# A change to a kernel

A Trainium2 kernel in raw Bass. Each change is traced through the code before it is run; then its result is given, and at the end why.

## The inputs

From the reference program:

~~~python
kernel_name = 'mk_adj_resnorm_d4_adj_64_10cda7'
~~~

The reference program's inputs, by name, type and shape:

~~~text
x: float32 [4096, 64]
adj: float32 [4096, 4096]
L0_gnn_weight: float32 [4, 64, 64]
L1_gnn_W_gat: float32 [64, 64]
L1_gnn_a_gat: float32 [128, 1]
L1_gnn_w_ih_e: float32 [192, 128]
L1_gnn_w_hh_e: float32 [192, 64]
L1_gnn_b_ih_e: float32 [192]
L1_gnn_b_hh_e: float32 [192]
L1_gnn_w_ih_n: float32 [192, 64]
L1_gnn_w_hh_n: float32 [192, 64]
L1_gnn_b_ih_n: float32 [192]
L1_gnn_b_hh_n: float32 [192]
L2_gnn_weight: float32 [64, 64]
L2_gnn_bias: float32 [64]
L3_gnn_weight: float32 [64, 64]
L3_gnn_bias: float32 [64]
~~~

## The kernel

This version passes the check below. Parts that the changes do not touch are left out, as marked.

~~~python
from contextlib import ExitStack
import numpy as np
import concourse.bass as bass
from concourse import mybir
ALU = mybir.AluOpType
ACT = mybir.ActivationFunctionType
AX_X = mybir.AxisListType.X
F32 = mybir.dt.float32
BF16 = mybir.dt.bfloat16
I16 = mybir.dt.int16
U8 = mybir.dt.uint8
P = 128
N = 4096
F = 64
NB = N // P
QC = 1024
NQ = N // QC
GB = 4
NS = NB // GB
HALF = 512
CB = QC // P
RING = 4
SLOTS = NQ * NS
# ... lines 24 to 29 left out
CODE_SCALE = 2.0 ** 27
# ... lines 31 to 33 left out
DIST_SCALE = 2.0 ** -2
TINY_PROD = 2.0 ** -64
TINY_GAP = 1.55e-5
TINY_SIZE = 2.0 ** -60
FAR = 2.0 ** 40
def adjacency_stack(nc, adjT, x, xT, cheb_w, gatWT, gat_a2, wieT, wheT, bie, bhe, winT, whnT, bin_, bhn,
# ... lines 40 to 43 left out
    with ctx:
        def sb(name, shape, dt=F32):
            return ctx.enter_context(nc.sbuf_tensor(name, shape, dt))
        def sem(name):
            return ctx.enter_context(nc.semaphore(name))
        ps = ctx.enter_context(nc.psum_tensor("ps", [P, 8, HALF], F32))
        WORK = 26 * 1024
        ring = sb("ring", [P, RING, GB, QC])
        X = sb("X", [P, NB, F])
        Y = sb("Y", [P, NB, F])
        room_f = sb("room_f", [P, CB, F])
        stage_words = sb("stage_words", [P, 2 * GB * P])
        turn_in = sb("turn_in", [P, QC])
# ... lines 57 to 59 left out
        stats = sb("stats", [P, 10, NB])
        work = sb("work", [P, WORK])
        ident = sb("ident", [P, P])
# ... lines 63 to 86 left out
        at = [0]
        def carve(words, reset=None):
            if reset is not None:
                at[0] = reset
            a = at[0]
            at[0] += words
            assert at[0] <= WORK, at[0]
            return work[:, a:a + words]
        T1 = carve(NB * F, 0).rearrange("p (b f) -> p b f", f=F)
# ... lines 96 to 108 left out
        more_words = carve(2 * 2 * QC // 2, 0)
        less_words = carve(2 * 2 * QC // 2)
# ... lines 111 to 148 stand in the diff
        rooms = [fold_odd[:, 4 * i:4 * i + 4, :].rearrange("p i c -> p (i c)").rearrange("p (b f) -> p b f", f=F)
# ... lines 150 to 170 left out
        units, off_units, own_units = [], [], []
# ... lines 172 to 192 left out
        for u in off_units:
            u.offs = u.place
            u.quad = u.place // GB
# ... lines 196 to 211 stand in the diff
            products_end.append(n - 1)
# ... lines 213 to 218 left out
        L2_TILES = [(Q, s) for part in ((0, 1, 2, 3), (4, 5), (6, 7)) for Q in (0, 1) for s in part]
# ... lines 220 to 225 stand in the diff
        block = ctx.enter_context(nc.Block())
# ... lines 227 to 249 left out
        turn_read = sem("turn_read")
# ... lines 251 to 258 stand in the diff
        rows_read = sem("rows_read")
# ... lines 260 to 278 left out
        exps_made = sem("exps_made")
# ... lines 280 to 288 stand in the diff
        support_read = sem("support_read")
        code_loaded = [sem(f"code_loaded{r}") for r in range(4)]
        decay_used = sem("decay_used")
# ... lines 292 to 294 left out
        sum2_copied = sem("sum2_copied")
        sum2_turned = sem("sum2_turned")
        sum2_read = sem("sum2_read")
# ... lines 298 to 310 stand in the diff
# ... lines 311 to 317 left out
        weighted = sem("weighted")
# ... lines 319 to 322 left out
        sums_cleared = sem("sums_cleared")
# ... lines 324 to 328 left out
        moved_kept = sem("moved_kept")
# ... lines 330 to 345 left out
# ... lines 346 to 351 stand in the diff
                self.t = t
                self.p, rest = divmod(t, SLOTS)
# ... lines 354 to 395 left out
        def _(sp):
# ... lines 397 to 442 left out
            def load_strip(quad):
                J, I = units[quad_ends[quad]].J, units[quad_ends[quad]].I
# ... lines 445 to 471 left out
        def _(pool):
            steps = [0]
            def step(ins):
                steps[0] += 1
                ins.then_inc(pool_steps, 1)
                pool.wait_ge(pool_steps, steps[0])
# ... lines 478 to 506 left out
            for i in range(SLOTS):
                pool.wait_ge(code_loaded[i % RING], (i // RING + 1) * 16)
                if i >= 2:
# ... lines 510 to 527 stand in the diff
                    pool.wait_ge(edges_in[0][u.place // 2 % 2], (u.place // 4 + 1) * 16)
                else:
                    pool.wait_ge(edges_in[1][u.place % 2], (u.place // 2 + 1) * 16)
                nc.gpsimd.tensor_tensor(u.edges, u.edges, u.angle, ALU.mult).then_inc(weighted, 1)
        @block.tensor
        def _(pe):
            def first(n):
# ... lines 535 to 736 left out
            def decayed(i):
# ... lines 738 to 761 left out
                mm.then_inc(decay_used, 1)
            def fold_sums(Q):
                pe.wait_ge(sum2_copied, 2 * (Q + 1))
                for c in range(CB):
# ... lines 766 to 771 stand in the diff
# ... lines 772 to 780 left out
# ... lines 781 to 807 stand in the diff
                    cols = slice(u.I * QC + h * HALF, u.I * QC + (h + 1) * HALF)
                    mm = nc.tensor.matmul(ps[:, u.banks + h, :], UT[:, u.rows * P:(u.rows + 1) * P], VT[:, cols],
                                          start=True, stop=True)
# ... lines 811 to 817 stand in the diff
                    mm = nc.tensor.matmul(ps[:, u.banks + h, :], signs_w[:, u.rows * P:(u.rows + 1) * P],
                                          signs_m[:, cols], start=False, stop=True, skip_group_check=True)
                mm.then_inc(far_added, 1)
# ... lines 821 to 826 stand in the diff
                                          start=True, stop=True)
                mm.then_inc(moved_made, 1)
            def turn_g(u, h):
                if h == 0:
# ... lines 831 to 836 stand in the diff
                mm.then_inc(g_turned, 1)
            def gather(u):
                pe.wait_ge(weighted, u.n + 1)
# ... lines 840 to 846 left out
            def mirror_products(quad, c):
                u = units[quad_ends[quad]]
                if c == 0:
# ... lines 850 to 853 left out
                    else:
                        pe.wait_ge(moved_kept, NQ)
                for t in range(2):
                    mm = nc.tensor.matmul(ps[t * F:(t + 1) * F, 7, 0:2 * P], points[:, u.I * CB + c, :],
                                          folded[quad % 2][c // 4][:, c % 4, t * 2 * P:(t + 1) * 2 * P],
# ... lines 859 to 872 stand in the diff
                if unit_at(n + 1):
                    distances(units[n + 1])
                if off_at(n - 2):
                    turn_g(units[n - 2], 1)
                if unit_at(n - 2):
                    gather(units[n - 2])
                for quad, c in products[n]:
# ... lines 880 to 887 stand in the diff
            for n in range(NQ):
                for j in range(GB):
                    for h in range(2):
                        cols = slice(n * HALF + j * P, n * HALF + (j + 1) * P)
# ... lines 892 to 900 left out
        def split_act(act):
            for t in range(NQ + 2):
                for m in range(3):
                    n = t - m
                    if 0 <= n < NQ:
# ... lines 906 to 910 left out
# ... lines 911 to 919 stand in the diff
# ... lines 920 to 976 left out
# ... lines 977 to 983 stand in the diff
            def copy_sums(n):
# ... lines 985 to 987 left out
                nc.scalar.activation(weighted_in[:, HALF:QC], ps[:, 1, :], ACT.Copy).then_inc(sums_copied[1], 1)
# ... lines 989 to 999 left out
            def read_hidden(n, blocks):
                if n:
                    act.wait_ge(layer1_sum, n)
                for c in blocks:
# ... lines 1004 to 1006 left out
                    nc.scalar.activation(hid[:, c, :, 2 * F:4 * F], halves[:, :, 2 * F:4 * F], ACT.Copy).then_inc(
                        hid_read, 1)
            def new_state(n):
# ... lines 1010 to 1016 stand in the diff
# ... lines 1017 to 1019 left out
                nc.scalar.activation(h2T, ps[:, 4, :], ACT.Copy).then_inc(h2T_copied, 1)
# ... lines 1021 to 1066 left out
            def make_decays(i):
# ... lines 1068 to 1071 left out
                nc.scalar.activation(decay[i % 2][:, 0:blocks, :].rearrange("p k (h c) -> p k h c", h=2),
                                     code_in[:, i % RING, :, 0:blocks, :].rearrange("p h k c -> p k h c"), ACT.Copy,
                                     scale=128.0).then_inc(decay_act, 1)
            def copy_sums2(Q):
                act.wait_ge(decay_used, ends_at(Q) + 1)
                if Q:
                    act.wait_ge(sum2_turned, Q)
# ... lines 1079 to 1084 stand in the diff
            exps(3)
# ... lines 1086 to 1096 left out
            part2(2, 2)
# ... lines 1098 to 1103 stand in the diff
            read_supports(3)
# ... lines 1105 to 1107 left out
            make_decays(13)
# ... lines 1109 to 1139 stand in the diff
                    act.wait_ge(sum_made, v.n + 1)
                    nc.scalar.activation(v.angle, v.angle, ACT.Ln, bias=1.0, scale=2.0 / DIST_SCALE).then_inc(
                        angle_made, 1)
                u = unit_at(n)
                if u:
# ... lines 1145 to 1152 left out
                    nc.scalar.activation(u.angle, u.log, ACT.Exp, scale=0.5).then_inc(root_made, 1)
                if unit_at(n + 1):
# ... lines 1155 to 1160 stand in the diff
                for c in range(CB):
                    b = n * CB + c
                    ins = nc.scalar.activation(Y[:, b, :], ps[:, 2 * n + c // GB, c % GB * P + F:(c % GB + 1) * P],
# ... lines 1164 to 1217 left out
        def _(dve):
            V = nc.vector
            def steps_on(s, base=0):
                n = [0]
                def step(ins):
                    n[0] += 1
# ... lines 1224 to 1235 stand in the diff
                step(V.tensor_scalar(stats[:, 1, blocks], stats[:, 0, blocks], 1.0 / F, None, ALU.mult))
                step(V.tensor_tensor(rows, rows, stats[:, 1, blocks].unsqueeze(2).broadcast_to([P, CB, F]),
                                     ALU.subtract))
# ... lines 1239 to 1258 stand in the diff
                for p in range(3):
# ... lines 1260 to 1293 left out
            def read_turned(n):
# ... lines 1295 to 1308 left out
                if last.p == 1:
                    dve.wait_ge(counts_turned, n - NQ + 1)
                    V.tensor_copy(degrees[:, last.blocks, :],
# ... lines 1312 to 1318 stand in the diff
                if rows_added[0]:
                    dve.wait_ge(row_added, rows_added[0])
                if a.p == 0 and a.s == 0:
                    ins = V.tensor_copy(row_sum[:, a.q, :], edges)
# ... lines 1323 to 1367 left out
            for a in tiles:
# ... lines 1369 to 1382 left out
                if a.s == 1 and a.turn:
# ... lines 1384 to 1390 stand in the diff
# ... lines 1391 to 1403 left out
            def gate_step(n, first):
                count = [first]
                def step(ins):
                    count[0] += 1
# ... lines 1408 to 1419 stand in the diff
                if n:
                    dve.wait_ge(hid_ready, n * CB)
                V.tensor_copy(weighted_in[:, 0:HALF], ps[:, 0, :]).then_inc(sums_copied[0], 1)
                V.tensor_copy(turn_in[:, 0:HALF], ps[:, 2, :]).then_inc(sums_copied[0], 1)
# ... lines 1424 to 1477 left out
            def end_gate(n):
                step = gate_step(n, 24)
                blocks = slice(n * CB, (n + 1) * CB)
# ... lines 1481 to 1504 stand in the diff
                V.tensor_tensor(Y[:, blocks, :], Y[:, blocks, :],
                                stats[:, 5, blocks].unsqueeze(2).broadcast_to(wide), ALU.mult).then_inc(normed[1], 1)
# ... lines 1507 to 1513 left out
            for q in range(NQ):
                for m in range(PAIRS):
# ... lines 1516 to 1542 left out
# ... lines 1543 to 1553 stand in the diff
# ... lines 1554 to 1569 left out
            def copy_sums2(Q):
                dve.wait_ge(decay_used, ends_at(Q) + 1)
                if Q:
                    dve.wait_ge(sum2_turned, Q)
# ... lines 1574 to 1579 stand in the diff
                V.tensor_tensor(Y[:, blocks, :], ps[:, 2 * Q, :].rearrange("p (c f) -> p c f", f=F), Y[:, blocks, :],
                                ALU.add).then_inc(sum2_read, 1)
# ... lines 1582 to 1595 stand in the diff
# ... lines 1596 to 1599 left out
# ... lines 1600 to 1608 stand in the diff
            make_decays(13)
# ... lines 1610 to 1651 stand in the diff
                                       ALU.max, ALU.mult).then_inc(prod_made, 1)
# ... lines 1653 to 1679 left out
            def keep_moved(n):
                dve.wait_ge(moved_made, n + 1)
                V.tensor_copy(x_moved[:, n * CB:(n + 1) * CB, :].rearrange("p c f -> p (c f)"),
                              ps[:, 7, :]).then_inc(moved_kept, 1)
            def make_points(n):
# ... lines 1685 to 1688 left out
                V.tensor_copy(points[:, blocks, F - 1:F], U[:, blocks, U_E:U_E + 1]).then_inc(points_made, 1)
            def make_scales():
                step = steps_on(scale_steps)
                step(V.tensor_scalar(kx, edge_sum[:], 1e-8, None, ALU.max))
# ... lines 1693 to 1708 stand in the diff
                    add_direct(v)
                if n - 1 in products_end[:-1]:
                    quad = products_end.index(n - 1)
# ... lines 1712 to 1720 left out
                if u:
                    dve.wait_ge(root_made, u.n + 1)
                    dve.wait_ge(far_added, u.n + 1)
                    V.scalar_tensor_tensor(u.angle, ps[:, u.banks:u.banks + 2, :].rearrange("p h c -> p (h c)"), 0.0,
# ... lines 1725 to 1734 stand in the diff
# ... lines 1735 to 1857 left out
~~~

## The check

Each version is built for the chip and then run in the instruction-level simulator with its race detector on. The run must end, and the outputs must be finite and agree with the reference within bounds. A version can fail by a data race, a semaphore race, a deadlock, NaN or inf, wrong values, a read of memory that it has not written, or a refusal by the build. The simulator fills memory that was never written with NaN and refuses most reads of bytes that still belong to an earlier tile.

## Change 1, to the kernel above

~~~diff
--- before.py
+++ after.py
@@ -111,38 +111,40 @@
         negs_words = carve(2 * 2 * QC)
         more, less = (w.bitcast(BF16).rearrange("p (t k c) -> p t k c", t=2, k=2) for w in (more_words, less_words))
         negs = negs_words.rearrange("p (t k c) -> p t k c", t=2, k=2)
+        parts2 = carve(NB * 3 * F // 2).bitcast(BF16).rearrange("p (b n) -> p b n", n=3 * F)
         hid = carve(CB * 8 * F).rearrange("p (c g n) -> p c g n", c=CB, g=2)
-        parts, parts2 = (carve(NB * 3 * F // 2).bitcast(BF16).rearrange("p (b n) -> p b n", n=3 * F) for _ in range(2))
+        parts = carve(NB * 3 * F // 2).bitcast(BF16).rearrange("p (b n) -> p b n", n=3 * F)
         weighted_in = carve(QC)
         hT = carve(QC)[0:F + 1, :]
         h2T = carve(HALF)
         own = carve(GB * P).rearrange("p (k c) -> p k c", k=GB)
+        shares = carve(CB * P).rearrange("p (c n f) -> p c n f", c=CB, n=2)
+        small = carve(16 * 2 * CB).rearrange("p (i c n) -> p i c n", i=16, c=CB)
         gate_words = carve(CB * 2 * F)
         gate = gate_words.rearrange("p (c g f) -> p c g f", c=CB, g=2)
-        square_room = gate_words[:, 0:CB * F].rearrange("p (c f) -> p c f", f=F)
-        shares = carve(CB * P).rearrange("p (c n f) -> p c n f", c=CB, n=2)
-        small = carve(16 * 2 * CB).rearrange("p (i c n) -> p i c n", i=16, c=CB)
         code_in = negs_words.bitcast(U8).rearrange("p (r h k c) -> p r h k c", r=4, h=2, k=GB)
         decay = [w.bitcast(I16).rearrange("p (k c) -> p k c", k=GB) for w in (more_words, less_words)]
         support = room_f
+        square_rooms = [None, gate_words[:, 0:CB * F].rearrange("p (c f) -> p c f", f=F), room_f[:]]
         MOVE = 96
-        U_COLS = MOVE + 5
+        U_COLS = 128
         KD = F + 5
         ROWS = 96
-        dist_region = carve(N, 0)
+        fold_hi = carve(4 * HALF, 0).rearrange("p (i c) -> p i c", c=HALF)
+        aggT = carve(N // 2)
+        angles = carve(3 * QC).rearrange("p (u c) -> p u c", u=3)
+        fold_odd = carve(8 * HALF).rearrange("p (i c) -> p i c", c=HALF)
+        assert at[0] == 11 * QC
+        U = carve(NB * U_COLS).rearrange("p (b f) -> p b f", f=U_COLS)
+        U_E, U_POS, U_NEG, U_B, U_A = range(F, F + 5)
+        dist_region = carve(N)
         UT = dist_region[0:ROWS, :]
         signs_w = dist_region[MOVE:MOVE + 3, 0:N // 2].bitcast(BF16)
         signs_m = dist_region[MOVE:MOVE + 3, N // 2:N].bitcast(BF16)
         VT = carve(N)[0:ROWS, :]
-        aggT = carve(N // 2)
-        logs = [turn_in[:], stage_words[:], carve(QC)]
-        angles = carve(3 * QC).rearrange("p (u c) -> p u c", u=3)
-        U = carve(NB * U_COLS).rearrange("p (b f) -> p b f", f=U_COLS)
-        U_E, U_POS, U_NEG, U_B, U_A = range(F, F + 5)
+        logs = [stage_words[:], carve(QC), turn_in[:]]
         kc, kx = stats[:, 4, :], stats[:, 6, :]
         fold_lo = Y[:].rearrange("p b f -> p (b f)").rearrange("p (i c) -> p i c", c=HALF)
-        fold_hi = carve(4 * HALF).rearrange("p (i c) -> p i c", c=HALF)
-        fold_odd = carve(8 * HALF).rearrange("p (i c) -> p i c", c=HALF)
         folded = [(fold_odd[:, 0:4, :], fold_odd[:, 4:8, :]), (fold_lo, fold_hi)]
         x_moved = carve(NB * F).rearrange("p (b f) -> p b f", f=F)
         points = ring[:, 1, 2:4, :].rearrange("p k c -> p (k c)").rearrange("p (b f) -> p b f", f=F)
@@ -196,16 +198,19 @@
             u.cols = slice(u.place % GB * P, (u.place % GB + 1) * P)
         quad_ends = [u.n for u in off_units if u.place % GB == GB - 1]
         LAST_PERIOD = UNITS + 3
+        COPIED = (1, 2, 3, 5)
+        MOVED_AT = (1, 2, 3, 9)
+        ROWS_AT = 4
         POINTS_AT = [1, 8, 11]
         products = [[] for _ in range(LAST_PERIOD)]
         products_end = []
         n = 0
         for quad, end in enumerate(quad_ends):
-            n = max(n, end + 3)
+            n = max(n, end + 3, MOVED_AT[-1] + 2)
             left = list(range(CB))
             while left:
                 turns = sum(units[i].off for i in (n - 1, n - 2) if i < UNITS)
-                room = len(left) if end == quad_ends[-1] else 2 if turns == 2 else 1
+                room = len(left) if end == quad_ends[-1] else 2 if turns == 2 or quad == 0 else 1
                 products[n] += [(quad, c) for c in left[:room]]
                 left = left[room:]
                 n += 1
@@ -220,6 +225,10 @@
         L2_TILES += [(Q, s) for Q in (2, 3) for s in range(NS)]
         def ends_at(Q):
             return L2_TILES.index((Q, NS - 1))
+        SUM_AT, READ_AT, SPREAD_AT = (15, 17, 25), (17, 19, 27), (18, 20, 28)
+        TURN_AT, OUT_AT = (22, 23, 31), (24, 25)
+        GROUPS = ((0, 1), (2,), (3,))
+        ROOT_AT, SCALE_AT = (21, 29), (22, 30)
         ACT_ONLY = 8
         def dve_decays(i):
             return max(i - ACT_ONLY, 0)
@@ -251,8 +260,8 @@
         counts_copied = sem("counts_copied")
         counts_turned = sem("counts_turned")
         counts_read = sem("counts_read")
-        norm_steps = [sem(f"norm_steps{l}") for l in range(3)]
-        norm_root = [sem(f"norm_root{l}") for l in range(3)]
+        norm0_steps = sem("norm0_steps")
+        root0_made = sem("root0_made")
         normed = [sem(f"normed{l}") for l in range(3)]
         out_stored = sem("out_stored")
         rows_turned = sem("rows_turned")
@@ -280,9 +289,11 @@
         new_raw = sem("new_raw")
         new_made = sem("new_made")
         layer1_sum = sem("layer1_sum")
-        norm1_steps = sem("norm1_steps")
-        var1_made = sem("var1_made")
+        row_steps = [None] + [sem(f"row_steps{l}") for l in (1, 2)]
+        var_made = [None] + [sem(f"var_made{l}") for l in (1, 2)]
         root1_made = sem("root1_made")
+        root2_made = sem("root2_made")
+        scale2_steps = sem("scale2_steps")
         h2T_ready = sem("h2T_ready")
         h2T_copied = sem("h2T_copied")
         support_ready = sem("support_ready")
@@ -298,13 +309,12 @@
         bias_added = sem("bias_added")
         ext_steps = sem("ext_steps")
         ext_ready = sem("ext_ready")
-        rows_made = sem("rows_made")
-        rows_cleared = sem("rows_cleared")
         uv_ready = sem("uv_ready")
         ut_copied = sem("ut_copied")
         vt_copied = sem("vt_copied")
         vt_tail_copied = sem("vt_tail_copied")
         signs_copied = sem("signs_copied")
+        last_signs_copied = sem("last_signs_copied")
         dist_ready = sem("dist_ready")
         raised = sem("raised")
         far_added = sem("far_added")
@@ -346,6 +356,7 @@
         rows_out = sem("rows_out")
         N_PUTS = 20
         GATE_STEPS = 25
+        SCALE2_STEPS = 18
         NORM_SUMS = 5
         class Tile:
             def __init__(self, t):
@@ -510,18 +521,14 @@
                     pool.wait_ge(decay_used, i - 1)
                 nc.gpsimd.tensor_scalar(decay[i % 2][:, 3, :].rearrange("p (h c) -> p h c", h=2),
                                         code_in[:, i % RING, :, 3, :], 128.0, None, ALU.mult).then_inc(decay_pool, 1)
-            pool.wait_ge(decay_used, SLOTS)
-            nc.gpsimd.memset(UT[F:ROWS, :], 0.0).then_inc(rows_cleared, 1)
-            nc.gpsimd.memset(VT[F:ROWS, :], 0.0).then_inc(rows_cleared, 1)
-            pool.wait_ge(norm_steps[2], NQ * NORM_SUMS + 1)
-            for n in range(NQ):
-                cols = slice(n * QC, (n + 1) * QC)
-                pool.wait_ge(ut_copied, n + 1)
+            for h in range(2):
+                cols = slice(3 * QC + h * HALF, 3 * QC + (h + 1) * HALF)
+                pool.wait_ge(ut_copied, 4 + h)
                 nc.gpsimd.tensor_scalar(signs_w[:, cols], UT[F:F + 3, cols], -FAR / DIST_SCALE, None,
-                                        ALU.mult).then_inc(signs_copied, 1)
-                pool.wait_ge(vt_tail_copied, n + 1)
-                nc.gpsimd.tensor_copy(signs_m[:, cols], VT[F:F + 3, cols]).then_inc(signs_copied, 1)
-            pool.wait_ge(signs_copied, 2 * NQ)
+                                        ALU.mult).then_inc(last_signs_copied, 1)
+                pool.wait_ge(vt_tail_copied, 4 + h)
+                nc.gpsimd.tensor_copy(signs_m[:, cols], VT[F:F + 3, cols]).then_inc(last_signs_copied, 1)
+            pool.wait_ge(last_signs_copied, 4)
             for u in units:
                 pool.wait_ge(g_made, u.n + 1)
                 if u.off:
@@ -766,6 +773,25 @@
                     mm = nc.tensor.matmul(ps[:, 2 * Q, c * F:(c + 1) * F], turn_in[:, c * P:(c + 1) * P], fold[:],
                                           start=True, stop=True)
                 mm.then_inc(sum2_turned, 1)
+            def turn_nodes(n):
+                pe.wait_ge(ext_ready, n + 1)
+                for c in range(CB):
+                    mm = nc.tensor.transpose(ps[:, 2 * n + c // 4, (c % 4) * P:(c % 4 + 1) * P], U[:, n * CB + c, :],
+                                             ident[:])
+                mm.then_inc(uv_ready, 1)
+            def wait_for_copies(n):
+                pe.wait_ge(ut_copied, n)
+                pe.wait_ge(vt_copied, n)
+                pe.wait_ge(vt_tail_copied, n)
+            def turn_last_nodes(h):
+                if h == 0:
+                    pe.wait_ge(ext_ready, NQ)
+                    pe.wait_ge(moved_kept, NQ - 1)
+                else:
+                    wait_for_copies(4)
+                for c in range(GB):
+                    mm = nc.tensor.transpose(ps[:, 7, c * P:(c + 1) * P], U[:, 3 * CB + h * GB + c, :], ident[:])
+                mm.then_inc(uv_ready, 1)
             turn_h(3)
             score(3)
             decayed(0)
@@ -781,27 +807,13 @@
             supports(3)
             for i in range(12, SLOTS):
                 decayed(i)
-                for Q in range(NQ - 1):
-                    if i == ends_at(Q) + 2:
-                        fold_sums(Q)
-            fold_sums(NQ - 1)
-            pe.wait_ge(sum2_read, NQ)
-            def turn_nodes(n):
-                pe.wait_ge(ext_ready, n + 1)
-                if n >= 2:
-                    pe.wait_ge(ut_copied, n - 1)
-                    pe.wait_ge(vt_copied, n - 1)
-                    pe.wait_ge(vt_tail_copied, n - 1)
-                for c in range(CB):
-                    bank = 4 + 2 * (n % 2) + c // 4
-                    mm = nc.tensor.transpose(ps[0:U_COLS, bank, (c % 4) * P:(c % 4 + 1) * P], U[:, n * CB + c, :],
-                                             ident[:])
-                mm.then_inc(uv_ready, 1)
+                if i in SUM_AT:
+                    fold_sums(SUM_AT.index(i))
+                if i in TURN_AT:
+                    turn_nodes(TURN_AT.index(i))
             def distances(u):
-                if u.n == 0:
-                    pe.wait_ge(ut_copied, u.I + 1)
-                    pe.wait_ge(vt_copied, u.I + 1)
-                    pe.wait_ge(vt_tail_copied, u.I + 1)
+                if u.first:
+                    wait_for_copies(COPIED[u.I])
                 if u.n >= 2:
                     pe.wait_ge(sum_made, u.n - 1)
                 for h in range(2):
@@ -811,7 +823,9 @@
                 mm.then_inc(dist_ready, 1)
             def push_apart(u):
                 if u.first:
-                    pe.wait_ge(signs_copied, 2 * (u.I + 1))
+                    pe.wait_ge(signs_copied, 2 * min(u.I + 1, 3))
+                if u.first and u.I == 3:
+                    pe.wait_ge(last_signs_copied, 4)
                 pe.wait_ge(prod_made, u.n + 1)
                 for h in range(2):
                     cols = slice(u.I * QC + h * HALF, u.I * QC + (h + 1) * HALF)
@@ -821,6 +835,10 @@
             def move_x(n):
                 if n:
                     pe.wait_ge(moved_kept, n)
+                else:
+                    pe.wait_ge(sum2_copied, 2 * NQ)
+                if n >= 2:
+                    wait_for_copies(COPIED[n])
                 for c in range(CB):
                     b = n * CB + c
                     mm = nc.tensor.matmul(ps[:, 7, c * F:(c + 1) * F], UT[0:F, b * P:(b + 1) * P], w3_sb[:],
@@ -831,6 +849,8 @@
                     pe.wait_ge(g_made, u.n + 1)
                 if u.offs or h:
                     pe.wait_ge(mirror_weighted, 2 * u.offs + h)
+                else:
+                    pe.wait_ge(sum2_read, NQ)
                 for c in range(GB):
                     mm = nc.tensor.transpose(ps[:, 6, c * P:(c + 1) * P],
                                              u.angle[:, (h * GB + c) * P:(h * GB + c + 1) * P], ident[:])
@@ -859,14 +879,8 @@
                                           start=c == 0, stop=c == CB - 1)
                 if c == CB - 1:
                     mm.then_inc(mirrored, 1)
-            turn_nodes(0)
-            turn_nodes(1)
             distances(units[0])
-            turn_nodes(2)
-            turn_nodes(3)
-            pe.wait_ge(ut_copied, NQ)
-            pe.wait_ge(vt_copied, NQ)
-            pe.wait_ge(vt_tail_copied, NQ)
+            fold_sums(NQ - 1)
             for n in range(LAST_PERIOD):
                 if unit_at(n):
                     push_apart(units[n])
@@ -880,8 +894,10 @@
                     mirror_products(quad, c)
                 if off_at(n - 1):
                     turn_g(units[n - 1], 0)
-                if 1 <= n < 1 + NQ:
-                    move_x(n - 1)
+                if n in MOVED_AT:
+                    move_x(MOVED_AT.index(n))
+                if n in (5, 7):
+                    turn_last_nodes((n - 5) // 2)
             pe.wait_ge(sum_made, UNITS)
             pe.wait_ge(direct_added, len(ends))
             pe.wait_ge(mirror_added, len(quad_ends))
@@ -911,9 +927,9 @@
                         rest = (Y if m else X)[:, blocks, :]
                         nc.scalar.activation(parts[:, blocks, m * F:(m + 1) * F], rest, ACT.Copy).then_inc(
                             part_made[0][m], 1)
-        def norm_act(act, l):
-            act.wait_ge(norm_steps[l], NQ * NORM_SUMS + 1)
-            nc.scalar.activation(stats[:, 4, :], stats[:, 3, :], ACT.Sqrt).then_inc(norm_root[l], 1)
+        def norm_act(act):
+            act.wait_ge(norm0_steps, NQ * NORM_SUMS + 1)
+            nc.scalar.activation(stats[:, 4, :], stats[:, 3, :], ACT.Sqrt).then_inc(root0_made, 1)
         @block.scalar
         def _(act):
             def put(dst, src):
@@ -977,7 +993,7 @@
             copy_product(act, turns0 - 1)
             for u in range(2):
                 act.wait_ge(codes_stored[u], SLOTS * 16)
-            norm_act(act, 0)
+            norm_act(act)
             act.wait_ge(rows_turned, 1)
             split_act(act)
             act.preload_act_table_set("exp_and_others")
@@ -1010,7 +1026,7 @@
                 act.wait_ge(new_raw, n + 1)
                 nc.scalar.activation(gate[:], gate[:], ACT.Tanh).then_inc(new_made, 1)
             def root1(n):
-                act.wait_ge(var1_made, n + 1)
+                act.wait_ge(var_made[1], n + 1)
                 blocks = slice(n * CB, (n + 1) * CB)
                 nc.scalar.activation(stats[:, 4, blocks], stats[:, 3, blocks], ACT.Sqrt).then_inc(root1_made, 1)
             def copy_rows(n):
@@ -1079,6 +1095,24 @@
                 else:
                     act.wait_ge(hid_ready, NB)
                 nc.scalar.activation(turn_in[:, HALF:QC], ps[:, 2 * Q + 1, :], ACT.Copy).then_inc(sum2_copied, 1)
+            def root2(g):
+                quarters_in = GROUPS[g]
+                blocks = slice(quarters_in[0] * CB, (quarters_in[-1] + 1) * CB)
+                act.wait_ge(var_made[2], quarters_in[-1] + 1)
+                nc.scalar.activation(stats[:, 4, blocks], stats[:, 3, blocks], ACT.Ln).then_inc(root2_made, 1)
+                act.wait_ge(root2_made, 2 * g + 1)
+                nc.scalar.activation(stats[:, 5, blocks], stats[:, 4, blocks], ACT.Exp, scale=-0.5).then_inc(
+                    root2_made, 1)
+            def copy_nodes(n):
+                act.wait_ge(uv_ready, n + 1)
+                cols = slice(n * QC, (n + 1) * QC)
+                banks = ps[:, 2 * n:2 * n + 2, :].rearrange("p h c -> p (h c)")
+                nc.scalar.activation(UT[:, cols], banks[0:ROWS], ACT.Copy, scale=-2.0 * DIST_SCALE).then_inc(
+                    ut_copied, 1)
+                nc.scalar.activation(VT[F:ROWS, cols], banks[MOVE:U_COLS], ACT.Copy).then_inc(vt_tail_copied, 1)
+                nc.scalar.activation(signs_w[:, cols], banks[F:F + 3], ACT.Copy, scale=2.0 * FAR).then_inc(
+                    signs_copied, 1)
+                nc.scalar.activation(signs_m[:, cols], banks[MOVE:MOVE + 3], ACT.Copy).then_inc(signs_copied, 1)
             copy_sums(3)
             copy_h(3)
             make_decays(0)
@@ -1098,6 +1132,7 @@
             make_decays(4)
             make_decays(5)
             root1(3)
+            act.preload_act_table_set("natural_log_exp_and_others")
             for i in range(6, 12):
                 make_decays(i)
             copy_rows(3)
@@ -1109,31 +1144,27 @@
             part2(3, 2)
             for i in range(14, SLOTS):
                 make_decays(i)
-                for Q in range(NQ - 1):
-                    if i == ends_at(Q) + 2:
-                        copy_sums2(Q)
+                if i in SUM_AT:
+                    copy_sums2(SUM_AT.index(i))
+                if i in ROOT_AT:
+                    root2(ROOT_AT.index(i))
+                if i in OUT_AT:
+                    copy_nodes(OUT_AT.index(i))
             copy_sums2(NQ - 1)
-            norm_act(act, 2)
-            act.preload_act_table_set("natural_log_exp_and_others")
-            def copy_nodes(n):
-                act.wait_ge(uv_ready, n + 1)
-                act.wait_ge(rows_cleared, 2)
-                cols = slice(n * QC, (n + 1) * QC)
-                banks = ps[:, 4 + 2 * (n % 2):6 + 2 * (n % 2), :]
-                nc.scalar.activation(UT[0:KD, cols], banks[0:KD], ACT.Copy, scale=-2.0 * DIST_SCALE).then_inc(
+            def copy_last_nodes(h):
+                act.wait_ge(uv_ready, 4 + h)
+                cols = slice(3 * QC + h * HALF, 3 * QC + (h + 1) * HALF)
+                nc.scalar.activation(UT[:, cols], ps[0:ROWS, 7, :], ACT.Copy, scale=-2.0 * DIST_SCALE).then_inc(
                     ut_copied, 1)
-                nc.scalar.activation(VT[F:KD, cols], banks[MOVE:U_COLS], ACT.Copy).then_inc(vt_tail_copied, 1)
+                nc.scalar.activation(VT[F:ROWS, cols], ps[MOVE:U_COLS, 7, :], ACT.Copy).then_inc(vt_tail_copied, 1)
             def raise_dist(u):
                 act.wait_ge(dist_ready, u.n + 1)
                 if u.n >= 3:
                     act.wait_ge(g_made, u.n - 2)
                 nc.scalar.activation(u.log, ps[:, u.banks:u.banks + 2, :].rearrange("p h c -> p (h c)"),
                                      ACT.Relu, bias=DIST_SCALE, scale=1.0).then_inc(raised, 1)
-            copy_nodes(0)
-            copy_nodes(1)
             raise_dist(units[0])
             copy_nodes(2)
-            copy_nodes(3)
             for n in range(LAST_PERIOD):
                 v = unit_at(n - 1)
                 if v:
@@ -1155,6 +1186,10 @@
                     raise_dist(units[n + 1])
                 if u:
                     nc.scalar.activation(u.log, u.log, ACT.Exp, scale=-0.5).then_inc(inv_made, 1)
+                if n == 3:
+                    root2(2)
+                if n in (6, 8):
+                    copy_last_nodes((n - 6) // 2)
             def scale_sums(n):
                 act.wait_ge(sums_read, n + 1)
                 act.wait_ge(scales_made, 1)
@@ -1224,12 +1259,12 @@
                     ins.then_inc(s, 1)
                     dve.wait_ge(s, base + n[0])
                 return step
-            def norm_sums(l, n, squares):
+            def norm_sums(n, squares):
                 count = [0]
                 def step(ins):
                     count[0] += 1
-                    ins.then_inc(norm_steps[l], 1)
-                    dve.wait_ge(norm_steps[l], (n - 1) * NORM_SUMS + count[0])
+                    ins.then_inc(norm0_steps, 1)
+                    dve.wait_ge(norm0_steps, (n - 1) * NORM_SUMS + count[0])
                 blocks = bass.ds((n - 1) * CB, CB)
                 rows = Y[:, blocks, :]
                 step(V.tensor_reduce(stats[:, 0, blocks], rows, AX_X, ALU.add))
@@ -1239,20 +1274,20 @@
                 step(V.tensor_tensor(squares, rows, rows, ALU.mult))
                 step(V.tensor_reduce(stats[:, 2, blocks], squares, AX_X, ALU.add))
                 assert count[0] == NORM_SUMS
-            def norm_scale(l):
-                step = steps_on(norm_steps[l], NQ * NORM_SUMS)
+            def norm_scale():
+                step = steps_on(norm0_steps, NQ * NORM_SUMS)
                 step(V.tensor_scalar(stats[:, 3, :], stats[:, 2, :], 1.0 / F, EPS, ALU.mult, ALU.add))
-                dve.wait_ge(norm_root[l], 1)
+                dve.wait_ge(root0_made, 1)
                 step(V.reciprocal(stats[:, 5, :], stats[:, 4, :]))
             def norm_rows(l, n):
                 blocks = slice(n * CB, (n + 1) * CB)
                 V.tensor_tensor(X[:, blocks, :], Y[:, blocks, :],
                                 stats[:, 5, blocks].unsqueeze(2).broadcast_to([P, CB, F]),
                                 ALU.mult).then_inc(normed[l], 1)
-            def norm(l):
-                norm_scale(l)
+            def norm():
+                norm_scale()
                 for n in range(NQ):
-                    norm_rows(l, n)
+                    norm_rows(0, n)
             def make_weights():
                 dve.wait_ge(consts_in, N_PUTS * 16)
                 dve.wait_ge(consts_made, 1)
@@ -1312,7 +1347,7 @@
                                   ps[:, 2, 0:2 * CB].rearrange("p (c n) -> p c n", n=2)).then_inc(counts_read, 1)
                 if last.p == 2:
                     dve.wait_ge(turn_read, n + 1)
-                    norm_sums(0, last.q + 1, T1[:, last.blocks, :])
+                    norm_sums(last.q + 1, T1[:, last.blocks, :])
             rows_added = [0]
             def add_rows(a, k):
                 edges = a.room[:, k, :]
@@ -1384,7 +1419,7 @@
                     read_turned(a.turn - 1)
             copy_product_dve(turns0 - 1)
             read_turned(turns0 - 1)
-            norm(0)
+            norm()
             dve.wait_ge(rows_turned, 1)
             V.tensor_copy(edge_sum[:], ps[:, 2, 0:NB]).then_inc(rows_read, 1)
             def split():
@@ -1408,12 +1443,12 @@
                     ins.then_inc(gate_steps, 1)
                     dve.wait_ge(gate_steps, n * GATE_STEPS + count[0])
                 return step
-            def norm1_step(n, first):
+            def row_step(l, n, first):
                 count = [first]
                 def step(ins):
                     count[0] += 1
-                    ins.then_inc(norm1_steps, 1)
-                    dve.wait_ge(norm1_steps, n * 6 + count[0])
+                    ins.then_inc(row_steps[l], 1)
+                    dve.wait_ge(row_steps[l], n * (7 - l) + count[0])
                 return step
             def copy_sums(n):
                 dve.wait_ge(pair_used, (n + 1) * PAIRS + 2)
@@ -1481,24 +1516,23 @@
                 step(V.tensor_tensor(gate[:, :, 0, :], gate[:, :, 0, :], diag[:, blocks].unsqueeze(2).broadcast_to(wide),
                                      ALU.mult))
                 V.tensor_tensor(Y[:, blocks, :], gate[:, :, 0, :], X[:, blocks, :], ALU.add).then_inc(layer1_sum, 1)
-            def centre_rows(n):
-                step = norm1_step(n, 0)
+            def centre_rows(l, n):
+                step = row_step(l, n, 0)
                 blocks = slice(n * CB, (n + 1) * CB)
-                dve.wait_ge(layer1_sum, n + 1)
+                dve.wait_ge(layer1_sum if l == 1 else bias_added, n + 1)
                 step(V.tensor_reduce(stats[:, 0, blocks], Y[:, blocks, :], AX_X, ALU.add))
                 step(V.tensor_scalar(stats[:, 1, blocks], stats[:, 0, blocks], 1.0 / F, None, ALU.mult))
                 step(V.tensor_tensor(Y[:, blocks, :], Y[:, blocks, :],
                                      stats[:, 1, blocks].unsqueeze(2).broadcast_to(wide), ALU.subtract))
-            def row_spread(n):
-                step = norm1_step(n, 3)
+            def row_spread(l, n):
+                step = row_step(l, n, 3)
                 blocks = slice(n * CB, (n + 1) * CB)
-                step(V.tensor_tensor(square_room, Y[:, blocks, :], Y[:, blocks, :], ALU.mult))
-                step(V.tensor_reduce(stats[:, 2, blocks], square_room, AX_X, ALU.add))
-                l = 1
+                step(V.tensor_tensor(square_rooms[l], Y[:, blocks, :], Y[:, blocks, :], ALU.mult))
+                step(V.tensor_reduce(stats[:, 2, blocks], square_rooms[l], AX_X, ALU.add))
                 V.tensor_scalar(stats[:, 3, blocks], stats[:, 2, blocks], 1.0 / F, EPS, ALU.mult, ALU.add).then_inc(
-                    var1_made, 1)
+                    var_made[l], 1)
             def scale_rows1(n):
-                step = norm1_step(n, 5)
+                step = row_step(1, n, 5)
                 blocks = slice(n * CB, (n + 1) * CB)
                 dve.wait_ge(root1_made, n + 1)
                 step(V.reciprocal(stats[:, 5, blocks], stats[:, 4, blocks]))
@@ -1543,11 +1577,11 @@
                     if q and m == 3:
                         score_gate(q - 1)
                     if q >= 2 and m == 4:
-                        centre_rows(q - 2)
+                        centre_rows(1, q - 2)
                     if q and m == 5:
                         share_gate(q - 1)
                     if q >= 2 and m == 6:
-                        row_spread(q - 2)
+                        row_spread(1, q - 2)
                     if q >= 2 and m == 7:
                         scale_rows1(q - 2)
                     if q and m == 8:
@@ -1574,6 +1608,47 @@
                 else:
                     dve.wait_ge(hid_ready, NB)
                 V.tensor_copy(turn_in[:, 0:HALF], ps[:, 2 * Q, :]).then_inc(sum2_copied, 1)
+            def scale2(g):
+                count = [g * SCALE2_STEPS]
+                def step(ins):
+                    count[0] += 1
+                    ins.then_inc(scale2_steps, 1)
+                    dve.wait_ge(scale2_steps, count[0])
+                blocks = slice(GROUPS[g][0] * CB, (GROUPS[g][-1] + 1) * CB)
+                tmp, total, var, room2, inv, norm2, gap, row_scale = (
+                    stats[:, i, blocks] for i in (0, 2, 3, 4, 5, 6, 7, 9))
+                u_a, u_b = U[:, blocks, U_A], U[:, blocks, U_B]
+                dve.wait_ge(root2_made, 2 * (g + 1))
+                dve.wait_ge(ext_steps, 1)
+                step(V.scalar_tensor_tensor(tmp, inv, -0.5, var, ALU.mult, ALU.mult))
+                step(V.tensor_tensor(tmp, tmp, inv, ALU.mult))
+                step(V.scalar_tensor_tensor(inv, tmp, 1.5, inv, ALU.add, ALU.mult))
+                step(V.tensor_tensor(room2, total, inv, ALU.mult))
+                step(V.tensor_tensor(norm2, room2, inv, ALU.mult))
+                step(V.tensor_scalar(gap, norm2, -1.0, 1.0, ALU.mult, ALU.add))
+                step(V.scalar_tensor_tensor(room2, gap, -1.0, gap, ALU.mult, ALU.max))
+                step(V.tensor_scalar(room2, room2, TINY_GAP, None, ALU.max))
+                step(V.reciprocal(u_a, room2))
+                step(V.tensor_tensor(row_scale, inv, u_a, ALU.mult))
+                step(V.tensor_tensor(u_b, norm2, u_a, ALU.mult))
+                step(V.tensor_tensor(U[:, blocks, U_E], u_b, u_a, ALU.add))
+                step(V.tensor_scalar(U[:, blocks, U_POS], gap, 0.0, None, ALU.is_ge))
+                step(V.tensor_scalar(U[:, blocks, U_NEG], gap, 0.0, None, ALU.is_lt))
+                step(V.tensor_scalar(U[:, blocks, MOVE + 1], U[:, blocks, U_NEG], 0.5, None, ALU.mult))
+                step(V.tensor_scalar(U[:, blocks, MOVE + 2], U[:, blocks, U_POS], 0.5, None, ALU.mult))
+                step(V.tensor_scalar(U[:, blocks, MOVE + 3], u_a, -0.5, None, ALU.mult))
+                step(V.tensor_scalar(U[:, blocks, MOVE + 4], u_b, -0.5, None, ALU.mult))
+                for n in GROUPS[g]:
+                    rows = slice(n * CB, (n + 1) * CB)
+                    V.tensor_tensor(U[:, rows, 0:F], Y[:, rows, :],
+                                    stats[:, 9, rows].unsqueeze(2).broadcast_to(wide), ALU.mult).then_inc(ext_ready, 1)
+            def copy_nodes(n):
+                dve.wait_ge(uv_ready, n + 1)
+                V.tensor_copy(VT[0:F, n * QC:(n + 1) * QC],
+                              ps[0:F, 2 * n:2 * n + 2, :].rearrange("p h c -> p (h c)")).then_inc(vt_copied, 1)
+            def copy_last_nodes(h):
+                dve.wait_ge(uv_ready, 4 + h)
+                V.tensor_copy(VT[0:F, 3 * QC + h * HALF:3 * QC + (h + 1) * HALF], ps[0:F, 7, :]).then_inc(vt_copied, 1)
             def read_sums2(Q):
                 dve.wait_ge(sum2_turned, Q + 1)
                 blocks = slice(Q * CB, (Q + 1) * CB)
@@ -1582,14 +1657,13 @@
                 dve.wait_ge(sum2_read, Q + 1)
                 V.tensor_tensor(Y[:, blocks, :], Y[:, blocks, :], b2_sb[:].unsqueeze(1).broadcast_to(wide),
                                 ALU.add).then_inc(bias_added, 1)
-                dve.wait_ge(bias_added, Q + 1)
-                norm_sums(2, Q + 1, square_room)
+                centre_rows(2, Q)
             copy_sums(3)
             join_gate(2)
             end_gate(2)
             score_gate(3)
-            centre_rows(2)
-            row_spread(2)
+            centre_rows(1, 2)
+            row_spread(1, 2)
             share_gate(3)
             scale_rows1(2)
             weigh_sums(3)
@@ -1600,9 +1674,10 @@
             update_gate(3)
             join_gate(3)
             end_gate(3)
-            centre_rows(3)
-            row_spread(3)
+            centre_rows(1, 3)
+            row_spread(1, 3)
             scale_rows1(3)
+            V.memset(U[:, :, F:U_COLS], 0.0).then_inc(ext_steps, 1)
             for i in range(ACT_ONLY, 13):
                 make_decays(i)
             rest2(3, 0)
@@ -1610,42 +1685,18 @@
             rest2(3, 1)
             for i in range(14, SLOTS):
                 make_decays(i)
-                for Q in range(NQ - 1):
-                    if i == ends_at(Q) + 2:
-                        copy_sums2(Q)
-                    if i == ends_at(Q) + 4:
-                        read_sums2(Q)
+                if i in SUM_AT:
+                    copy_sums2(SUM_AT.index(i))
+                if i in READ_AT:
+                    read_sums2(READ_AT.index(i))
+                if i in SPREAD_AT:
+                    row_spread(2, SPREAD_AT.index(i))
+                if i in SCALE_AT:
+                    scale2(SCALE_AT.index(i))
+                if i in OUT_AT:
+                    copy_nodes(OUT_AT.index(i))
             copy_sums2(NQ - 1)
-            read_sums2(NQ - 1)
-            step = steps_on(ext_steps)
-            step(V.memset(U[:, :, F:U_COLS], 0.0))
-            norm_scale(2)
-            norm2, gap, inv_gap, row_scale, room2 = (stats[:, i, :] for i in (6, 7, 8, 9, 4))
-            step(V.tensor_tensor(room2, stats[:, 2, :], stats[:, 5, :], ALU.mult))
-            step(V.tensor_tensor(norm2, room2, stats[:, 5, :], ALU.mult))
-            step(V.tensor_scalar(gap, norm2, -1.0, 1.0, ALU.mult, ALU.add))
-            step(V.scalar_tensor_tensor(inv_gap, gap, -1.0, gap, ALU.mult, ALU.max))
-            step(V.tensor_scalar(inv_gap, inv_gap, TINY_GAP, None, ALU.max))
-            step(V.reciprocal(inv_gap, inv_gap))
-            step(V.tensor_tensor(row_scale, stats[:, 5, :], inv_gap, ALU.mult))
-            step(V.tensor_copy(U[:, :, U_A], inv_gap))
-            step(V.tensor_tensor(U[:, :, U_B], norm2, inv_gap, ALU.mult))
-            step(V.tensor_tensor(U[:, :, U_E], U[:, :, U_B], inv_gap, ALU.add))
-            step(V.tensor_scalar(U[:, :, U_POS], gap, 0.0, None, ALU.is_ge))
-            step(V.tensor_scalar(U[:, :, U_NEG], gap, 0.0, None, ALU.is_lt))
-            step(V.tensor_scalar(U[:, :, MOVE + 1], U[:, :, U_NEG], 0.5, None, ALU.mult))
-            step(V.tensor_scalar(U[:, :, MOVE + 2], U[:, :, U_POS], 0.5, None, ALU.mult))
-            step(V.tensor_scalar(U[:, :, MOVE + 3:MOVE + 4], inv_gap.unsqueeze(2), -0.5, None, ALU.mult))
-            step(V.tensor_scalar(U[:, :, MOVE + 4], U[:, :, U_B], -0.5, None, ALU.mult))
-            for n in range(NQ):
-                blocks = slice(n * CB, (n + 1) * CB)
-                V.tensor_tensor(U[:, blocks, 0:F], Y[:, blocks, :],
-                                row_scale[:, blocks].unsqueeze(2).broadcast_to([P, CB, F]),
-                                ALU.mult).then_inc(ext_ready, 1)
-            def copy_nodes(n):
-                dve.wait_ge(vt_tail_copied, n + 1)
-                banks = ps[:, 4 + 2 * (n % 2):6 + 2 * (n % 2), :]
-                V.tensor_copy(VT[0:F, n * QC:(n + 1) * QC], banks[0:F]).then_inc(vt_copied, 1)
+            gap = stats[:, 7, :]
             def multiply(u):
                 dve.wait_ge(raised, u.n + 1)
                 V.scalar_tensor_tensor(u.log, ps[:, u.banks:u.banks + 2, :].rearrange("p h c -> p (h c)"), 0.0, u.log,
@@ -1693,16 +1744,12 @@
                 step(V.reciprocal(stats[:, 0, :], kx))
                 step(V.tensor_scalar(kx, gap, MIN_NORM, -0.5, ALU.max, ALU.mult))
                 step(V.tensor_tensor(kx, kx, stats[:, 0, :], ALU.mult))
-                step(V.tensor_tensor(kc, kx, inv_gap, ALU.mult))
+                step(V.tensor_tensor(kc, kx, U[:, :, U_A], ALU.mult))
                 step(V.tensor_tensor(kc, kc, gap, ALU.mult))
                 V.tensor_scalar(kc, kc, -DIST_SCALE, None, ALU.mult).then_inc(scales_made, 1)
-            V.memset(aggT[:], 0.0).then_inc(sums_cleared, 1)
+            multiply(units[0])
             make_points(0)
-            copy_nodes(0)
-            copy_nodes(1)
-            multiply(units[0])
             copy_nodes(2)
-            copy_nodes(3)
             for n in range(LAST_PERIOD):
                 v = unit_at(n - 3)
                 if v and v.last:
@@ -1725,10 +1772,21 @@
                                            u.angle, ALU.max, ALU.add).then_inc(sum_made, 1)
                 if unit_at(n + 1):
                     multiply(units[n + 1])
-                if 2 <= n < 2 + NQ:
-                    norm_rows(2, n - 2)
-                if 2 <= n < 2 + NQ:
-                    keep_moved(n - 2)
+                if n == 0:
+                    read_sums2(NQ - 1)
+                if n == 1:
+                    row_spread(2, NQ - 1)
+                if n == 2:
+                    dve.wait_ge(decay_used, SLOTS)
+                    V.memset(aggT[:], 0.0).then_inc(sums_cleared, 1)
+                if n == 4:
+                    scale2(2)
+                if ROWS_AT <= n < ROWS_AT + NQ:
+                    norm_rows(2, n - ROWS_AT)
+                if n - 1 in MOVED_AT:
+                    keep_moved(MOVED_AT.index(n - 1))
+                if n in (6, 8):
+                    copy_last_nodes((n - 6) // 2)
                 if n in POINTS_AT:
                     make_points(POINTS_AT.index(n) + 1)
                 if n == POINTS_AT[-1] + 2:
~~~

### Trace

1. Hunks in order.
- Carving: `parts2` moves before `hid`, `gate_words` goes last, `U_COLS` is 128, and `dist_region`, `VT`, `logs`, `U`, `fold_*` and `aggT` are re-placed.
- Schedule: `COPIED`, `MOVED_AT`, `ROWS_AT`, a later start for quad 0; `SUM_AT`, `READ_AT`, `SPREAD_AT`, `ROOT_AT`, `SCALE_AT`, `TURN_AT`, `OUT_AT`, `GROUPS`.
- Semaphores: `norm0_steps`, `root0_made`, `row_steps`, `var_made`, `root2_made`, `scale2_steps`, `last_signs_copied` in; `norm_steps`, `norm_root`, `norm1_steps`, `var1_made`, `rows_made`, `rows_cleared` out.
- Pool: the memsets and the four-quarter sign copies become two half copies for quarter 3.
- PE: `turn_nodes` moves into layer 2 with banks 2n, 2n+1; `turn_last_nodes` uses bank 7 at n = 5, 7; waits of `distances`, `push_apart`, `move_x`, `turn_g` change; `fold_sums(NQ - 1)` moves.
- ACT: `root2`, `copy_nodes` with signs, `copy_last_nodes` at n = 6, 8, an earlier table preload.
- DVE: `centre_rows`/`row_spread` take `l`; `scale2`, `copy_nodes`, `copy_last_nodes`; `U` cleared early; period work at n = 0, 1, 2, 4, 6, 8.

2. Does the new carving fit 26624 words? Layer carve: `more_words` 0, `less_words` 2048, `negs_words` 4096, `parts2` 8192, `hid` 11264, `parts` 15360, `weighted_in` 18432, `hT` 19456, `h2T` 20480, `own` 20992, `shares` 21504, `small` 22528, `gate_words` 22784 to 23808. Last stage: `fold_hi` 0, `aggT` 2048, `angles` 4096, `fold_odd` 7168 to 11264, which meets the assert; `U` 11264 to 15360, `dist_region` to 19456, `VT` to 23552, the log to 24576, `x_moved` to 26624. In bytes that is 106496 of 106496. `assert at[0] <= WORK` holds with nothing spare. Whether lines 150 to 170 carve more is not printed.

3. Does clearing `U` early harm a live buffer? `V.memset(U[:, :, F:U_COLS], 0.0)` lands inside `hid`, after `scale_rows1(3)` on DVE, past `join_gate(3)` and `end_gate(3)`. `parts2`, still live through layer 2, ends at 11264, where `U` begins. No overlap is visible; `hid`'s readers are partly left out.

4. Are rows 69 to 95 of `UT` and `VT` written now that Pool's memsets are gone? Transposed columns 69 to 95 and 101 to 127 of `U` are zero by the memset. `UT[:, cols]` takes `banks[0:ROWS]`, and `VT[F:ROWS, cols]` takes `banks[MOVE:U_COLS]`, 32 rows. Every row read by `distances` has a writer.

5. Are the sign scales the same? Before: `UT` = -2·DIST_SCALE·bank times -FAR/DIST_SCALE, which is 2·FAR·bank. Now ACT uses `scale=2.0 * FAR` for quarters 0 to 2, and Pool keeps the old form for quarter 3. Equal.

6. Do the step counts match? `scale2` has 18 `step` calls against `SCALE2_STEPS = 18`. `row_step` uses `n * (7 - l)`: 6 for layer 1 (3 + 2 + 1) and 5 for layer 2 (3 + 2). Both agree.

7. Does layer 2 itself run through? `ends_at` gives 13, 15, 23, 31, so `SUM_AT` and `READ_AT` equal the old points. At i = 20 DVE does `row_spread(2, 1)`, so `var_made[2]` reaches 2; ACT `root2(0)` at 21 waits for 2 and brings `root2_made` to 2; DVE `scale2(0)` at 22 waits for 2 and raises `ext_ready` to 2; PE turns quarters 0 and 1 at 22 and 23; copies come at 24 and 25. Banks 0 to 3 were last read by `read_sums2` and `copy_sums2`, which precede `ext_ready` or were waited for in `fold_sums`. The third trip, 28, 29, 30, 31, has the same shape. No cycle here.

8. Is `turn_in` free as `logs[2]`? If units rotate through `logs`, unit 2 first writes it after `dist_ready` 3, which PE raises in period 1, after `fold_sums(3)`. The Trainium skill's TensorE page says matmuls complete in program order, so the reads of `turn_in` are done. Closed.

9. Now the last quarter's semaphores. `ut_copied` gets one increment from each of `copy_nodes(0)`, `(1)`, `(2)`: 3 in all. Values 4 and 5 come only from `copy_last_nodes(0)` and `(1)`, placed on ACT at `if n in (6, 8)`. Each first does `act.wait_ge(uv_ready, 4 + h)`. `uv_ready` is 3 after `turn_nodes(2)`; value 4 comes only from PE's `turn_last_nodes(0)` under `if n in (5, 7)`.

10. Who waits on those values? Pool: `pool.wait_ge(ut_copied, 4 + h)` with h = 0 needs 4, then comes `pool.wait_ge(last_signs_copied, 4)`, and only afterwards `for u in units:`. That loop holds the printed increment of `weighted`: `nc.gpsimd.tensor_tensor(u.edges, u.edges, u.angle, ALU.mult).then_inc(weighted, 1)`. Pool's waits are in program order on its own stream, so no unit is weighted until both halves of quarter 3 have been copied.

11. Does anything before PE's period 5 need `weighted`? PE period loop: `if unit_at(n - 2): gather(units[n - 2])`. At n = 2 this is `gather(units[0])`, whose first line is `pe.wait_ge(weighted, u.n + 1)`, that is `weighted >= 1`. It was not changed by the diff.

12. Run by hand. PE periods 0 and 1 pass: `push_apart`, `distances`, `turn_g(units[0], 0)`, `move_x(0)`. In period 2 PE stops at `weighted >= 1`. Pool stands at `ut_copied >= 4` with the value 3. ACT can raise it only at n = 6 after `uv_ready >= 4`, and `uv_ready` is 3. PE would raise it at n = 5, behind the stop at n = 2. Thus PE waits for Pool, Pool for ACT, ACT for PE.

13. Could another path break it? In the earlier version all four `copy_nodes` ran before the period loop, so Pool's sign copies finished before gathering began. Here no printed line increments `weighted` outside Pool's loop, and Pool's loop already gives one per unit, matching `u.n + 1`. `edges_in` waits come after the stop. The cycle does not depend on timing.

14. Remaining places, briefly. `root2(2)` on ACT at n = 3 needs `var_made[2]` 4, given by DVE at n = 1. `scale2(2)` at n = 4 needs `root2_made` 6. Both are consistent, but PE's stop keeps the program from finishing whatever they do. `room_f` as the layer-2 square room follows the support reads through `decay_used`, as far as the printed lines show.

15. Weighing. The cycle of step 12 holds on every schedule. No race or unwritten read was found earlier on the printed lines; the full carve is at its limit but legal. The forecast is that the run stops with PE in `gather(units[0])`, Pool at `ut_copied` 4 and ACT unable to reach 4: a deadlock.

Verdict before the run: it deadlocks (chance of passing: 3 in 100).

### Result

The version failed with a data race.

~~~text
PsumBankConflict: PSUM bank conflict (core 0): Activation READ(ps) and the earlier DVE READ(ps) both use PSUM bank 0, partitions 0-31, and nothing orders them: the earlier instruction is DVE instruction #1037 and engine Activation is only synchronized with DVE instructions through #1033.
Prior Instruction I-13437 : DVE TensorCopy wait:S[uv_ready]>=1 out=[dt.float32@work_set+19456:[[26624, 64], [1, 1024]]] in=[dt.float32@ps_set:[[4096, 64], [1, 1024]]]  update:S[vt_copied]++1
Current Instruction I-9690 : ACT Activation wait:S[uv_ready]>=1 out=[dt.float32@work_set+15360:[[26624, 96], [1, 1024]]] in=[dt.float32@ps_set:[[4096, 96], [1, 1024]], 0, -0.5, 0] func=ActivationFunctionType.Copy  update:S[ut_copied]++1
~~~

## Trying a fix

Nothing orders two readers of `ps`. `turn_nodes(0)` raises `uv_ready` to 1 and releases both `copy_nodes(0)`: DVE instruction #1037 reads partitions 0-63, the Activation 0-95. Both touch bank 0, partitions 0-31; ACT knows DVE only through #1033. The change replaced DVE's wait for `vt_tail_copied` by `uv_ready`; `copy_last_nodes` repeats the slip on bank 7. DVE must wait for `ut_copied`: ACT's remaining reads start at partitions 64 and 96, outside DVE's quadrants. Behind this stands the cycle of steps 9 to 12: Pool wants `ut_copied` 4 before any `weighted`. PE's halves follow `gather(units[3])` and `gather(units[5])`, so Pool must weight four and six units first. Copying before units 6 and 8 supplies that without moving any transpose.

~~~diff
--- before.py
+++ after.py
@@ -522,13 +522,14 @@
                 nc.gpsimd.tensor_scalar(decay[i % 2][:, 3, :].rearrange("p (h c) -> p h c", h=2),
                                         code_in[:, i % RING, :, 3, :], 128.0, None, ALU.mult).then_inc(decay_pool, 1)
-            for h in range(2):
-                cols = slice(3 * QC + h * HALF, 3 * QC + (h + 1) * HALF)
-                pool.wait_ge(ut_copied, 4 + h)
-                nc.gpsimd.tensor_scalar(signs_w[:, cols], UT[F:F + 3, cols], -FAR / DIST_SCALE, None,
-                                        ALU.mult).then_inc(last_signs_copied, 1)
-                pool.wait_ge(vt_tail_copied, 4 + h)
-                nc.gpsimd.tensor_copy(signs_m[:, cols], VT[F:F + 3, cols]).then_inc(last_signs_copied, 1)
-            pool.wait_ge(last_signs_copied, 4)
             for u in units:
+                if u.n in (6, 8):
+                    h = (u.n - 6) // 2
+                    cols = slice(3 * QC + h * HALF, 3 * QC + (h + 1) * HALF)
+                    pool.wait_ge(ut_copied, 4 + h)
+                    nc.gpsimd.tensor_scalar(signs_w[:, cols], UT[F:F + 3, cols], -FAR / DIST_SCALE, None,
+                                            ALU.mult).then_inc(last_signs_copied, 1)
+                    pool.wait_ge(vt_tail_copied, 4 + h)
+                    nc.gpsimd.tensor_copy(signs_m[:, cols], VT[F:F + 3, cols]).then_inc(last_signs_copied, 1)
+                    pool.wait_ge(last_signs_copied, 2 * (h + 1))
                 pool.wait_ge(g_made, u.n + 1)
                 if u.off:
@@ -1644,9 +1645,9 @@
                                     stats[:, 9, rows].unsqueeze(2).broadcast_to(wide), ALU.mult).then_inc(ext_ready, 1)
             def copy_nodes(n):
-                dve.wait_ge(uv_ready, n + 1)
+                dve.wait_ge(ut_copied, n + 1)
                 V.tensor_copy(VT[0:F, n * QC:(n + 1) * QC],
                               ps[0:F, 2 * n:2 * n + 2, :].rearrange("p h c -> p (h c)")).then_inc(vt_copied, 1)
             def copy_last_nodes(h):
-                dve.wait_ge(uv_ready, 4 + h)
+                dve.wait_ge(ut_copied, 4 + h)
                 V.tensor_copy(VT[0:F, 3 * QC + h * HALF:3 * QC + (h + 1) * HALF], ps[0:F, 7, :]).then_inc(vt_copied, 1)
             def read_sums2(Q):
~~~

ACT's wide read now completes before DVE reads the same quadrants, for all five copies. Pool reaches the first half with `weighted` at 6 and the second at 8, enough for PE's transposes in periods 5 and 7. `last_signs_copied` still ends at 4. The risk is a first unit of `I == 3` earlier than unit 10, or a race in the re-placed carving that the first stop hid; both rest partly on left-out lines, so the odds are moderate. Chance of passing: 60 in 100.

The patched version failed with a data race.

~~~text
RaceCondition: Serialization hazard (Pool instruction with Q7 core 4 reading SBUF partitions 64-79 then Pool instruction with Q7 core 0 reading SBUF partitions 64-79): the earlier instruction is Pool instruction #73 and engine Pool is only synchronized with Pool instructions through #71 when the current instruction issues; two Q7 cores both reading, or both writing, the same 16 SBUF partitions at the same time can corrupt data and hang the Pool engine (seen on trn2 hardware). Make the Pool engine wait for the earlier instruction's completion before it issues the current one.
Earlier instruction:
I-860 :  PL TensorTensor wait:S[edges_in0_1]>=16 out=[dt.float32@ring_set+3072:[[16384, 128], [1, 1024]]] in=[dt.float32@ring_set+3072:[[16384, 128], [1, 1024]], dt.float32@work_set+6144:[[26624, 128], [1, 1024]]] op=AluOpType.mult  update:S[weighted]++1
Current instruction:
[cut]
~~~

### A second try, on top of the first

The first fault is gone, and Pool now runs past where the trace had it deadlock; the first patch fell short in its new place for the sign copies. The earlier instruction, Pool #73, is the `weighted` product of unit 5: its second input, `work_set+6144`, is the third of `angles`. It covers 128 partitions from 0, so Q7 core 4 reads 64-79. The current instruction is cut; likely it is the `tensor_scalar` before unit 6, whose operand `UT[F:F + 3, cols]` starts at partition 64, where core 0 serves 64-79. Pool is synchronized only through #71, and `ut_copied` says nothing of unit 5. A wait for `weighted` at `u.n`, counting units 0 to `u.n - 1`, orders both halves; the return is covered by the wait for `last_signs_copied`.

~~~diff
--- before.py
+++ after.py
@@ -526,4 +526,5 @@
                     h = (u.n - 6) // 2
                     cols = slice(3 * QC + h * HALF, 3 * QC + (h + 1) * HALF)
+                    pool.wait_ge(weighted, u.n)
                     pool.wait_ge(ut_copied, 4 + h)
                     nc.gpsimd.tensor_scalar(signs_w[:, cols], UT[F:F + 3, cols], -FAR / DIST_SCALE, None,
~~~

Before unit 6 the wait asks for 6 and before unit 8 for 8, exactly the products already issued, so it always ends and adds no cycle. It orders reads and writes of both halves after the full-width products; within a half both instructions use core 0 on the same partitions. What remains open is the later half of the run, periods 6 onward, and the re-placed buffers with left-out readers there. Chance of passing: 70 in 100.

The patched version passed the check.

The run confirms the three orders together: DVE after ACT's wide read, the sign copies among Pool's units, and Pool's wait for `weighted`. No run tested either wait on bank 7 alone, or showed the deadlock, and the patched version was not run on a chip. The patch cures the faults. It gives up the overlap of ACT's `UT` and DVE's `VT` reads, and Pool waits for every earlier product before each half. The first try's `weighted` at 6 and at 8 was too strong: without that wait, those products are issued when Pool reaches a half, but need not be finished. The second message's current instruction is cut; that it was the first half's sign copy is inferred, and the run that passed fits it.

## Why change 1 failed

The rule is in the first message and on the Trainium skill's PSUM page: two engines on one bank and 32-partition quadrant at the same time conflict, two reads included. Before the change DVE read only after ACT's last PSUM read of the quarter. A chip can be harmed: the page measured ScalarE-read against VectorE-read raising `PSUM_COLLISION` on every execute when the streams overlapped, mostly with wrong data.

The second fault came with the first patch. Program order on Pool is no barrier between its Q7 cores, which are counted from the operand's start partition.

The trace in hindsight. Step 7 went wrong. It lists "copies come at 24 and 25" and checks only earlier readers of banks 0 to 3 and the semaphore cycle. It does not ask whether ACT and DVE may read one bank at once, and step 1 had only named DVE's `copy_nodes`, not its new wait. The diff printed the removed `dve.wait_ge(vt_tail_copied, n + 1)` and both `uv_ready` waits. Step 15's "No race" and its forecast that the run stops in a deadlock are therefore false.

Steps 9 to 13 are sound on the printed lines, but no run showed their deadlock: the first run ended in layer 2, before the period loop, and the first patch took the cycle out along with the conflict. The patched version lacks it because Pool weights six units before the first half and eight before the second. The verdict named the deadlock because the conflict, which comes earlier, was missed.

To carry over. When a change replaces a wait between two engines that read one PSUM bank by a wait on the producer alone, check whether both readers can now be in the same bank and quadrant at once, since reads against reads collide too.
